# A change to a kernel

A Trainium2 kernel in raw Bass. Each change is traced through the code before it is run; then its result is given, and at the end why.

## The inputs

The reference program's inputs, by name, type and shape:

~~~text
x: float32 [128, 32, 512]
cond_128: float32 [128, 128]
L0_cond_W0: float32 [128, 128]
L0_cond_b0: float32 [128]
L0_cond_W1: float32 [128, 128]
L0_cond_b1: float32 [128]
L0_cond_W2: float32 [128, 8]
L0_cond_b2: float32 [8]
L0_cond_weight: float32 [8, 32, 32, 1]
L0_cond_bias_k: float32 [8, 32]
L0_ffn_W_base: float32 [512, 512]
L0_ffn_b_base: float32 [512]
L0_ffn_W_router: float32 [8, 512]
L0_ffn_b_router: float32 [8]
L0_ffn_lora_A: float32 [8, 512, 16]
L0_ffn_lora_B: float32 [8, 16, 512]
~~~

## The kernel

This version passes the check below.

~~~python
from contextlib import ExitStack
import concourse.bass as bass
from concourse import mybir
F32 = mybir.dt.float32
F32R = mybir.dt.float32r
U16 = mybir.dt.uint16
ALU = mybir.AluOpType
ACT = mybir.ActivationFunctionType
AX_X = mybir.AxisListType.X
LEAST = -3.4028235e38
P = 128
CH = 32
SPT = P // CH
E = 8
def adaln_ffn_program(nc: bass.Bass, x, cond, wk, proj, b_row, lora_b, consts, out):
    TOK, D = x.shape
    TILES = TOK // P
    C = D // P
    B = TOK // CH
    TERMS, GROUPS = 4, 3
    ROWS = CH * GROUPS
    K = CH // TERMS
    assert wk.shape[0] == ROWS
    HALF = (proj.shape[1] // C - P) // 2
    ER = lora_b.shape[0]
    R = ER // E
    BH, HH, EH = D // 2, ER // 2, E // 2
    assert HALF == BH + HH + EH and ER == P
    OG = P // CH
    NG = CH // OG
    EARLY = 8
    AHEAD = 6
    LAST = TILES - 1
    FIRST_TRANSPOSE_AT, TRANSPOSE_AT, LORA_AT, LATE_LORA_AT = 16, 12, 20, 18
    LATE = range(TILES - 4)
    BY_DMA = range(1, TILES - 4)
    SMALL = HALF - BH
    QUARTER = HALF // 2
    SIDE = QUARTER - SMALL
    BUFS = 3
    ctx = ExitStack()
    with ctx:
        def sb(name, shape, dt=F32):
            return ctx.enter_context(nc.sbuf_tensor(name, shape, dt))
        def sem(name):
            return ctx.enter_context(nc.semaphore(name))
        xs = sb("xs", [P, TILES + 1, D])
        mixm = sb("mixm", [P, TILES, P])
        agg_late = sb("agg_late", [P, NG, B - SPT * EARLY])
        y_hi = sb("y_hi", [P, 2, C, P], F32R)
        y_lo = sb("y_lo", [P, 2, C, P], F32R)
        proj_raw = sb("proj_raw", [P, C, 2 * HALF + P])
        proj_sum = sb("proj_sum", [P, 2, HALF])
        proj_sum_b = sb("proj_sum_b", [P, 2, HALF])
        v0 = sb("v0", [P, 2, HALF])
        proj_hi = sb("proj_hi", [P, C, 2, HALF], F32R)
        proj_lo = sb("proj_lo", [P, C, 2, HALF], F32R)
        lb_raw = sb("lb_raw", [P, D])
        lb_hi = sb("lb_hi", [P, 2 * D], F32R)
        lb_lo = sb("lb_lo", [P, 2 * D], F32R)
        csum_all = sb("csum", [P, 2 * (HALF + SMALL)])
        ones = sb("ones", [P, P])
        ones8 = sb("ones8", [P, E])
        b_base = sb("b_base", [P, D])
        ab_row = sb("ab_row", [P, 2, D])
        warm = sb("warm", [P, 1])
        cond_sb = sb("cond_sb", [P, cond.shape[1]])
        const_sb = sb("const_sb", [P, consts.shape[1]])
        wk_raw = sb("wk_raw", [ROWS, wk.shape[1]])
        wk_signed = sb("wk_signed", [ROWS, wk.shape[1]], F32R)
        wk_terms = sb("wk_terms", [ROWS, wk.shape[1]], F32R)
        h0 = sb("h0", [P, B])
        h1 = sb("h1", [P, B])
        lg = sb("lg", [B, K])
        nmx = sb("nmx", [B, 1])
        esum = sb("esum", [B, 1])
        rsum = sb("rsum", [B, 1])
        att = sb("att", [B, 2 * GROUPS, 2, K], F32R)
        attT = sb("attT", [ROWS, B], F32R)
        abias = sb("abias", [P, TILES, 1])
        zb = sb("zb", [P, TILES, E])
        tau = sb("tau", [P, 2])
        hb = sb("hb", [P, 2, ER])
        g = sb("g", [P, 2, ER])
        g_parts = sb("g_parts", [P, 2, 2, ER], U16)
        gT_parts = sb("gT_parts", [P, 2, 2, P], U16)
        gT = sb("gT", [P, 2, P])
        gT_hi = sb("gT_hi", [P, 2, P], F32R)
        gT_lo = sb("gT_lo", [P, 2, P], F32R)
        at = 0
        def columns(n, tile):
            nonlocal at
            at += n
            return tile[:, at - n:at]
        embT, w0, b0, w1, w2, b2, b_router, b1, sign, is_lo = (columns(n, cond_sb) for n in (B, P, 1, P, K, K, E, 1, 1, 1))
        at = 0
        ident, inv_k = (columns(n, const_sb) for n in (P, E))
        ps_y_all = ctx.enter_context(nc.psum_tensor("ps_y", [P, 2, 512], F32))
        ps_o_all = ctx.enter_context(nc.psum_tensor("ps_o", [P, 2 * BUFS, 512], F32))
        ps_o_flat = ps_o_all[:, :, :].rearrange("p b n -> p (b n)")
        def ps_y(p):
            return ps_y_all[:, p, :].rearrange("p (c n) -> p c n", c=C)
        def ps_out(t):
            b = 2 * (t % BUFS)
            return ps_o_all[:, b:b + 2, :]
        def ps_half(t, h):
            return ps_out(t)[:, h, SMALL * (1 - h):SMALL * (1 - h) + HALF]
        def ps_base(t):
            return ps_out(t)[:, :, SMALL:HALF]
        def ps_small(t):
            b = 2 * (t % BUFS) * 512 + HALF
            return ps_o_flat[:, b:b + 2 * (512 - HALF)].rearrange("p (h n) -> p h n", h=2)[:, :, 0:SMALL]
        def ps_gT(t):
            return ps_out(t)[:, 1, HALF:HALF + P]
        csum_base = csum_all[:, :].rearrange("p (h n) -> p h n", h=2)[:, :, 0:BH]
        csum_small = csum_all[:, BH:BH + 2 * SMALL].rearrange("p (h n) -> p h n", h=2)
        def raw(c):
            return proj_raw[:, c, 0:2 * HALF].rearrange("p (h n) -> p h n", h=2)
        def route_scratch(bank, first):
            return [bank[:, first + n * E:first + (n + 1) * E] for n in range(5)]
        ps_mid_last, ps_outer_last = ps_out(LAST)[:, 0, 0:HALF], ps_out(LAST)[:, 1, 0:HALF]
        ps_small_last = ps_mid_last[:, SIDE:SIDE + 2 * SMALL].rearrange("p (h n) -> p h n", h=2)
        ps_mid_base = ps_out(LAST)[:, 0, 0:2 * (HALF - SIDE)].rearrange("p (h n) -> p h n", h=2)[:, :, 0:SIDE]
        ps_outer_base = ps_outer_last.rearrange("p (h n) -> p h n", h=2)
        ps_gT_last = ps_y_all[:, LAST % 2, 256:256 + P]
        ps_scratch_last = ps_out(LAST)[:, 0, :]
        def mid(row):
            return row[:, QUARTER:QUARTER + 2 * SIDE].rearrange("p (h n) -> p h n", h=2)
        def outer(row):
            return row[:, 0:2 * (D - QUARTER)].rearrange("p (h n) -> p h n", h=2)[:, :, 0:QUARTER]
        ps_h0, ps_h1, ps_lg = ps_y_all[:, 0, 0:B], ps_y_all[:, 1, 0:B], ps_y_all[:, 0, 128:128 + K]
        ps_ex = ps_y_all[:, 0, 136:136 + K]
        ps_attT, ps_abias = ps_y_all[0:ROWS, 1, 128:128 + B], ps_y_all[:, 0, 256:256 + B]
        ps_warm = ps_o_all[:, 3, 0:2 * P]
        ps_csum = ps_o_all[:, 2:4, 0:HALF]
        ps_csum_base = ps_o_flat[:, 2 * 512:2 * 512 + 2 * (512 + SMALL)].rearrange("p (h n) -> p h n", h=2)[:, :, 0:BH]
        ps_csum_small = ps_o_flat[:, 2 * 512 + BH:3 * 512 + BH].rearrange("p (h n) -> p h n", h=2)[:, :, 0:SMALL]
        ps_agg = ps_o_all[:, 4:6, :].rearrange("p c (g b) -> p (c g) b", b=B)
        cond_in, wk_in = sem("cond_in"), sem("wk_in")
        b_row_in, const_in, lb_in = sem("b_row_in"), sem("const_in"), sem("lb_in")
        proj_in = [sem(f"proj_in{c}") for c in range(C)]
        x_in = [sem(f"x_in{t}") for t in range(TILES)]
        warm_set, warmed, stored, ones_set, ones8_set = (sem(n) for n in ("warm_set", "warmed", "stored", "ones_set", "ones8_set"))
        h0_mm, h0_done, h1_mm, h1_done, lg_mm = (sem(n) for n in ("h0_mm", "h0_done", "h1_mm", "h1_done", "lg_mm"))
        soft, exp_done, att_done = sem("soft"), sem("exp_done"), sem("att_done")
        att_mm, attT_done, abias_mm, abias_done = (sem(n) for n in ("att_mm", "attT_done", "abias_mm", "abias_done"))
        agg_mm, mixm_zeroed, mixm_act, mixm_dve = (sem(n) for n in ("agg_mm", "mixm_zeroed", "mixm_act", "mixm_dve"))
        agg_act, agg_dve = sem("agg_act"), sem("agg_dve")
        proj_hi_done = [sem(f"proj_hi_done{c}") for c in range(C)]
        csum_mm, wk_split = sem("csum_mm"), sem("wk_split")
        csum_small_done, csum_base_done = sem("csum_small_done"), sem("csum_base_done")
        proj_added, proj_added_b, proj_sum_done = sem("proj_added"), sem("proj_added_b"), sem("proj_sum_done")
        v0_mm, v0_done = sem("v0_mm"), sem("v0_done")
        proj_lo_done = [sem(f"proj_lo_done{c}") for c in range(C)]
        lb_hi_done, lb_lo_done = sem("lb_hi_done"), sem("lb_lo_done")
        zb_part, zb_done = sem("zb_part"), sem("zb_done")
        x_ab_done, x_sum_done, ab_row_done = sem("x_ab_done"), sem("x_sum_done"), sem("ab_row_done")
        y_mm, y_hi_done, y_lo_done = sem("y_mm"), sem("y_hi_done"), sem("y_lo_done")
        proj_mm, g_done, gT_mm, gT_hi_done, gT_lo_done = (sem(n) for n in ("proj_mm", "g_done", "gT_mm", "gT_hi_done", "gT_lo_done"))
        parted, gT_in, joined = sem("parted"), sem("gT_in"), sem("joined")
        z_done, zs_done, cs_done, tau_done, wgt_done = (sem(n) for n in ("z_done", "zs_done", "cs_done", "tau_done", "wgt_done"))
        out_mm, out_done = sem("out_mm"), sem("out_done")
        half_mm, half_done = sem("half_mm"), sem("half_done")
        mid_mm, mid_done, outer_mm, outer_done = (sem(n) for n in ("mid_mm", "mid_done", "outer_mm", "outer_done"))
        def late_mix(copy, j, s):
            q = slice(CH * s, CH * s + CH)
            return copy(mixm[q, EARLY:TILES, q].rearrange("p t (g j) -> p j t g", j=OG)[:, j],
                        agg_late[CH * j:CH * j + CH].rearrange("p g (t s) -> p s t g", s=SPT)[:, s])
        x_t = x.rearrange("(t p) d -> t p d", p=P)
        out_t = out.rearrange("(t p) d -> t p d", p=P)
        block = ctx.enter_context(nc.Block())
        @block.sync
        def _(sp):
            def load(t):
                sp.dma_start(xs[:, t, :], x_t[t]).then_inc(x_in[t], 16)
            def store(t):
                sp.wait_ge(out_done, t + 1)
                sp.dma_start(out_t[t], xs[:, t, :]).then_inc(stored, 16)
            w = proj.shape[1] // C
            def load_proj(c):
                sp.dma_start(proj_raw[:, c, :], proj[:, c * w:(c + 1) * w]).then_inc(proj_in[c], 16)
            sp.dma_start(cond_sb[:, :], cond).then_inc(cond_in, 16)
            load_proj(0)
            sp.dma_start(wk_raw[:, :], wk).then_inc(wk_in, 16)
            load_proj(1)
            sp.dma_start(const_sb[:, :], consts).then_inc(const_in, 16)
            load_proj(2)
            load_proj(3)
            load(1)
            load(2)
            sp.dma_start(lb_raw[:, :], lora_b).then_inc(lb_in, 16)
            load(0)
            sp.dma_start(b_base[:, :], b_row.broadcast_to([P, D])).then_inc(b_row_in, 16)
            for t in range(3, AHEAD):
                load(t)
            for t in range(LAST - 1):
                if t + AHEAD < TILES:
                    load(t + AHEAD)
                store(t)
            xs_last = xs[:, LAST:TILES + 1, :].rearrange("p t d -> p (t d)")
            sp.wait_ge(mid_done, 1)
            sp.dma_start(mid(out_t[LAST]), mid(xs_last)).then_inc(stored, 16)
            row = out_t[LAST].rearrange("p (h n) -> p h n", h=2)
            sp.wait_ge(outer_done, 1)
            sp.dma_start(row[:, 0, 0:QUARTER], outer(xs_last)[:, 0]).then_inc(stored, 16)
            sp.wait_ge(half_done, 1)
            sp.dma_start(out_t[LAST - 1][:, 0:BH], xs[:, LAST - 1, 0:BH]).then_inc(stored, 16)
            sp.wait_ge(stored, 16 * (TILES + 3))
        @block.gpsimd
        def _(pool):
            nc.gpsimd.memset(warm[:, :], 0.0).then_inc(warm_set, 1)
            nc.gpsimd.memset(ones[:, :], 1.0).then_inc(ones_set, 1)
            nc.gpsimd.memset(ones8[:, :], 1.0).then_inc(ones8_set, 1)
            nc.gpsimd.memset(mixm[:, 0:EARLY, :], 0.0).then_inc(mixm_zeroed, 1)
            nc.gpsimd.memset(mixm[:, EARLY:TILES, :], 0.0).then_inc(mixm_zeroed, 1)
            def residual(t):
                if t == 0:
                    pool.wait_ge(x_in[0], 16)
                else:
                    pool.wait_ge(y_mm, t)
                pool.wait_ge(ab_row_done, t + 1)
                nc.gpsimd.tensor_tensor(xs[:, t, :], xs[:, t, :], ab_row[:, t % 2, :], ALU.add).then_inc(x_ab_done, 1)
                pool.wait_ge(b_row_in, 16)
                pool.wait_ge(x_ab_done, t + 1)
                nc.gpsimd.tensor_tensor(xs[:, t, :], xs[:, t, :], b_base[:, :], ALU.add).then_inc(x_sum_done, 1)
            def lo_proj(c):
                pool.wait_ge(proj_hi_done[c], 1)
                nc.gpsimd.tensor_tensor(proj_lo[:, c, :, :], raw(c), proj_hi[:, c, :, :].bitcast(F32),
                                        ALU.subtract).then_inc(proj_lo_done[c], 1)
            pool.wait_ge(wk_split, 2)
            pool.wait_ge(proj_in[0], 16)
            pool.wait_ge(proj_in[1], 16)
            nc.gpsimd.tensor_tensor(proj_sum[:, :, :], raw(0), raw(1), ALU.add).then_inc(proj_added, 1)
            pool.wait_ge(proj_added, 1)
            pool.wait_ge(proj_added_b, 1)
            for h in range(2):
                nc.gpsimd.tensor_tensor(proj_sum[:, h, :], proj_sum[:, h, :], proj_sum_b[:, h, :],
                                        ALU.add).then_inc(proj_sum_done, 1)
            def router_bias(tiles, done):
                n = len(range(TILES)[tiles])
                for h in range(2):
                    zh = zb[:, tiles, EH * h:EH * h + EH]
                    nc.gpsimd.tensor_tensor(zh, abias[:, tiles, :].broadcast_to([P, n, EH]),
                                            csum_small[:, h, HH:SMALL].unsqueeze(1).broadcast_to([P, n, EH]),
                                            ALU.mult).then_inc(zb_part, 1)
                pool.wait_ge(zb_part, 2 * done)
                nc.gpsimd.tensor_tensor(zb[:, tiles, :], zb[:, tiles, :], b_router.unsqueeze(1).broadcast_to([P, n, E]),
                                        ALU.add).then_inc(zb_done, 1)
            lo_proj(1)
            lo_proj(2)
            pool.wait_ge(abias_done, SPT)
            pool.wait_ge(csum_small_done, 1)
            pool.wait_ge(cond_in, 16)
            router_bias(slice(0, EARLY), 1)
            lo_proj(3)
            residual(0)
            residual(1)
            router_bias(slice(EARLY, TILES), 2)
            for t in range(2, TILES):
                residual(t)
        @block.scalar
        def _(act):
            def hi_y(t):
                act.wait_ge(y_mm, t)
                nc.scalar.copy(y_hi[:, t % 2, :, :], ps_y(t % 2)).then_inc(y_hi_done, 1)
            def hi_proj(c):
                act.wait_ge(proj_in[c], 16)
                nc.scalar.copy(proj_hi[:, c, :, :], raw(c)).then_inc(proj_hi_done[c], 1)
            def scale_csum(t):
                if t >= 2:
                    act.wait_ge(x_ab_done, t - 1)
                nc.scalar.activation(ab_row[:, t % 2, :].rearrange("p (h n) -> p h n", h=2), csum_base,
                                     ACT.Copy, scale=abias[:, t, :]).then_inc(ab_row_done, 1)
            def hi_gT(t, ps, count):
                act.wait_ge(gT_mm, count if t < BY_DMA[0] else count - len(BY_DMA))
                nc.scalar.copy(gT_hi[:, t % 2, :], ps).then_inc(gT_hi_done, 1)
            def part_g(t):
                p, n = t % 2, t - BY_DMA[0] + 1
                act.wait_ge(g_done, t + 1)
                nc.scalar.copy(g_parts[:, p, :, :], g[:, p, :].bitcast(U16).rearrange("p (n h) -> p h n", h=2)).then_inc(parted, 1)
                act.wait_ge(parted, n)
                act.dma_start_transpose(gT_parts[:, p, :, :], g_parts[:, p, :, :].rearrange("p h n -> p (h n)")).then_inc(gT_in, 16)
            def join_g(t):
                p, n = t % 2, t - BY_DMA[0] + 1
                act.wait_ge(gT_in, 16 * n)
                nc.scalar.copy(gT[:, p, :].bitcast(U16).rearrange("p (n h) -> p h n", h=2), gT_parts[:, p, :, :]).then_inc(joined, 1)
                act.wait_ge(joined, n)
                nc.scalar.copy(gT_hi[:, p, :], gT[:, p, :]).then_inc(gT_hi_done, 1)
            def lay_out_mix(tiles, pairs):
                for j, s in pairs:
                    q = slice(CH * s, CH * s + CH)
                    cp = nc.scalar.copy(mixm[q, tiles, q].rearrange("p t (g j) -> p j t g", j=OG)[:, j],
                                        ps_agg[CH * j:CH * j + CH].rearrange("p g (t s) -> p s t g", s=SPT)[:, s, tiles])
                return cp
            act.wait_ge(warm_set, 1)
            nc.scalar.activation(warm[:, :], warm[:, :], ACT.Gelu).then_inc(warmed, 1)
            act.wait_ge(cond_in, 16)
            act.wait_ge(h0_mm, 1)
            nc.scalar.activation(h0[:, :], ps_h0, ACT.Gelu, bias=b0).then_inc(h0_done, 1)
            act.wait_ge(h1_mm, 1)
            nc.scalar.activation(h1[:, :], ps_h1, ACT.Gelu, bias=b1).then_inc(h1_done, 1)
            act.wait_ge(warmed, 1)
            nc.scalar.activation(warm[:, :], warm[:, :], ACT.Exp).then_inc(warmed, 1)
            act.wait_ge(soft, 2)
            nc.scalar.activation(ps_ex, lg[:, :], ACT.Exp, bias=nmx[:, :],
                                 accum_out=esum[:, :]).then_inc(exp_done, 1)
            for c in range(1, C - 1):
                hi_proj(c)
            quadrants = [(j, s) for j in range(OG // 2) for s in range(SPT)]
            act.wait_ge(agg_mm, 1)
            act.wait_ge(mixm_zeroed, 1)
            lay_out_mix(slice(0, EARLY), quadrants).then_inc(mixm_act, 1)
            for h in range(2):
                act.wait_ge(v0_mm, h + 1)
                nc.scalar.copy(v0[:, h, :], ps_out(0)[:, h, 0:HALF]).then_inc(v0_done, 1)
            hi_proj(C - 1)
            hi_y(1)
            act.wait_ge(csum_small_done, 1)
            nc.scalar.copy(csum_base, ps_csum_base).then_inc(csum_base_done, 1)
            act.wait_ge(abias_done, SPT)
            act.wait_ge(csum_base_done, 1)
            scale_csum(0)
            act.wait_ge(lb_in, 16)
            nc.scalar.copy(lb_hi[:, 0:D], lb_raw[:, :]).then_inc(lb_hi_done, 1)
            hi_y(2)
            late = slice(0, P // 2)
            nc.scalar.copy(agg_late[late], ps_agg[late, :, SPT * EARLY:]).then_inc(agg_act, 1)
            hi_gT(0, ps_gT(0), 1)
            scale_csum(1)
            act.wait_ge(mixm_zeroed, 2)
            act.wait_ge(agg_act, 1)
            for t in range(1, LAST - 1):
                hi_y(t + 2)
                if t - 1 in BY_DMA:
                    join_g(t - 1)
                if t in BY_DMA:
                    part_g(t)
                scale_csum(t + 1)
                if t not in BY_DMA:
                    hi_gT(t, ps_gT(t), t + 1)
                if t <= 4:
                    for j, s in quadrants[2 * t - 2:2 * t]:
                        cp = late_mix(nc.scalar.copy, j, s)
                    if t == 4:
                        cp.then_inc(mixm_act, 1)
            scale_csum(LAST)
            hi_gT(LAST, ps_gT_last, LAST)
            hi_gT(LAST - 1, ps_gT(LAST - 1), TILES)
            row = out_t[LAST].rearrange("p (h n) -> p h n", h=2)
            xs_last = xs[:, LAST:TILES + 1, :].rearrange("p t d -> p (t d)")
            act.wait_ge(outer_done, 1)
            act.dma_start(row[:, 1, BH - QUARTER:BH], outer(xs_last)[:, 1]).then_inc(stored, 16)
            act.wait_ge(half_done, 2)
            act.dma_start(out_t[LAST - 1][:, BH:D], xs[:, LAST - 1, BH:D]).then_inc(stored, 16)
        @block.vector
        def _(dve):
            def lo_proj(c):
                dve.wait_ge(proj_hi_done[c], 1)
                nc.vector.tensor_tensor(proj_lo[:, c, :, :], raw(c), proj_hi[:, c, :, :].bitcast(F32),
                                        ALU.subtract).then_inc(proj_lo_done[c], 1)
            dve.wait_ge(proj_in[0], 16)
            nc.vector.tensor_copy(proj_hi[:, 0, :, :], raw(0)).then_inc(proj_hi_done[0], 1)
            lo_proj(0)
            dve.wait_ge(lg_mm, 1)
            dve.wait_ge(cond_in, 16)
            nc.vector.tensor_tensor(lg[:, :], ps_lg, b2, ALU.add).then_inc(soft, 1)
            dve.wait_ge(soft, 1)
            nc.vector.tensor_reduce(nmx[:, :], lg[:, :], AX_X, ALU.max, negate=True).then_inc(soft, 1)
            dve.wait_ge(wk_in, 16)
            nc.vector.tensor_scalar(wk_signed[:, :], wk_raw[:, :], sign[0:ROWS], None, ALU.mult).then_inc(wk_split, 1)
            dve.wait_ge(wk_split, 1)
            nc.vector.scalar_tensor_tensor(wk_terms[:, :], wk_raw[:, :], is_lo[0:ROWS], wk_signed[:, :].bitcast(F32),
                                           ALU.mult, ALU.add).then_inc(wk_split, 1)
            dve.wait_ge(exp_done, 1)
            nc.vector.reciprocal(rsum[:, :], esum[:, :]).then_inc(soft, 1)
            dve.wait_ge(soft, 3)
            att_hi, att_lo = att[:, :, 0, :], att[:, :, 1, :]
            ex = ps_ex.unsqueeze(1).broadcast_to([B, 2 * GROUPS, K])
            nc.vector.tensor_scalar(att_hi, ex, rsum[:, :], None, ALU.mult).then_inc(soft, 1)
            dve.wait_ge(soft, 4)
            nc.vector.scalar_tensor_tensor(att_lo, ex, rsum[:, :], att_hi.bitcast(F32),
                                           ALU.mult, ALU.subtract).then_inc(att_done, 1)
            dve.wait_ge(att_mm, 1)
            nc.vector.tensor_copy(attT[:, :], ps_attT).then_inc(attT_done, 1)
            dve.wait_ge(proj_in[2], 16)
            dve.wait_ge(proj_in[3], 16)
            nc.vector.tensor_tensor(proj_sum_b[:, :, :], raw(2), raw(3), ALU.add).then_inc(proj_added_b, 1)
            quadrants = [(j, s) for j in range(OG // 2, OG) for s in range(SPT)]
            def lay_out_mix(tiles, pairs):
                for j, s in pairs:
                    q = slice(CH * s, CH * s + CH)
                    cp = nc.vector.tensor_copy(mixm[q, tiles, q].rearrange("p t (g j) -> p j t g", j=OG)[:, j],
                                               ps_agg[CH * j:CH * j + CH].rearrange("p g (t s) -> p s t g", s=SPT)[:, s, tiles])
                return cp
            dve.wait_ge(agg_mm, 1)
            dve.wait_ge(mixm_zeroed, 1)
            lay_out_mix(slice(0, EARLY), quadrants).then_inc(mixm_dve, 1)
            dve.wait_ge(abias_mm, 1)
            for s in range(SPT):
                q = slice(CH * s, CH * s + CH)
                nc.vector.tensor_copy(abias[q, :, 0], ps_abias[q].rearrange("p (t s) -> p s t", s=SPT)[:, s]).then_inc(abias_done, 1)
            dve.wait_ge(csum_mm, 1)
            nc.vector.tensor_copy(csum_small, ps_csum_small).then_inc(csum_small_done, 1)
            def lo_y(t):
                dve.wait_ge(y_hi_done, t)
                nc.vector.tensor_tensor(y_lo[:, t % 2, :, :], ps_y(t % 2), y_hi[:, t % 2, :, :].bitcast(F32),
                                        ALU.subtract).then_inc(y_lo_done, 1)
            lo_y(1)
            dve.wait_ge(ones8_set, 1)
            dve.wait_ge(const_in, 16)
            def lo_gT(t, ps, count):
                dve.wait_ge(gT_hi_done, count)
                nc.vector.tensor_tensor(gT_lo[:, t % 2, :], ps, gT_hi[:, t % 2, :].bitcast(F32),
                                        ALU.subtract).then_inc(gT_lo_done, 1)
            def route(t, ps, scratch, count):
                p = t % 2
                z, zs, cs, tau_k, wgt = scratch
                dve.wait_ge(proj_mm, count)
                nc.vector.tensor_tensor(z.rearrange("p (h e) -> p h e", h=2), ps[:, :, HH:HH + EH],
                                        zb[:, t, :].rearrange("p (h e) -> p h e", h=2), ALU.add).then_inc(z_done, 1)
                nc.vector.scalar_tensor_tensor(hb[:, p, :].rearrange("p (h n) -> p h n", h=2), csum_small[:, :, 0:HH],
                                               abias[:, t, :], ps[:, :, 0:HH],
                                               ALU.mult, ALU.add)
                dve.wait_ge(z_done, count)
                nc.vector.max(zs, z).then_inc(zs_done, 1)
                dve.wait_ge(zs_done, count)
                nc.vector.tensor_tensor_scan(cs, ones8[:, :], zs, -1.0, ALU.mult, ALU.add).then_inc(cs_done, 1)
                dve.wait_ge(cs_done, count)
                nc.vector.tensor_tensor_reduce(tau_k, cs, inv_k, 1.0, LEAST, ALU.mult, ALU.max,
                                               tau[:, p:p + 1]).then_inc(tau_done, 1)
                dve.wait_ge(tau_done, count)
                nc.vector.tensor_scalar(wgt, z, tau[:, p:p + 1], 0.0,
                                        ALU.subtract, ALU.max).then_inc(wgt_done, 1)
                dve.wait_ge(wgt_done, count)
                nc.vector.tensor_tensor(g[:, p, :].rearrange("p (e r) -> p e r", e=E),
                                        hb[:, p, :].rearrange("p (e r) -> p e r", e=E),
                                        wgt.unsqueeze(2).broadcast_to([P, E, R]), ALU.mult).then_inc(g_done, 1)
            def finish(t):
                dve.wait_ge(x_sum_done, t + 1)
                dve.wait_ge(out_mm, t + 1)
                nc.vector.tensor_tensor(xs[:, t, :].rearrange("p (h n) -> p h n", h=2), ps_base(t),
                                        xs[:, t, :].rearrange("p (h n) -> p h n", h=2), ALU.add).then_inc(out_done, 1)
            for t in range(LAST - 1):
                if t in (0, EARLY):
                    dve.wait_ge(zb_done, 1 if t == 0 else 2)
                route(t, ps_small(t), route_scratch(ps_out(t)[:, 0, :], HALF + SMALL), t + 1)
                lo_y(t + 2)
                if t - 1 in BY_DMA:
                    lo_gT(t - 1, gT[:, (t - 1) % 2, :], t)
                if t == 0:
                    late = slice(P // 2, P)
                    nc.vector.tensor_copy(agg_late[late], ps_agg[late, :, SPT * EARLY:]).then_inc(agg_dve, 1)
                    lo_gT(0, ps_gT(0), 1)
                    dve.wait_ge(lb_hi_done, 1)
                    nc.vector.tensor_tensor(lb_lo[:, 0:D], lb_raw[:, :], lb_hi[:, 0:D].bitcast(F32),
                                            ALU.subtract).then_inc(lb_lo_done, 1)
                    dve.wait_ge(mixm_zeroed, 2)
                    dve.wait_ge(agg_dve, 1)
                elif t not in BY_DMA:
                    lo_gT(t, ps_gT(t), t + 1)
                elif t <= 4:
                    for j, s in quadrants[2 * t - 2:2 * t]:
                        cp = late_mix(nc.vector.tensor_copy, j, s)
                    if t == 4:
                        cp.then_inc(mixm_dve, 1)
                if t - 1 in LATE:
                    finish(t - 1)
                if t not in LATE and t < LAST - 2:
                    finish(t)
            route(LAST, ps_small_last, route_scratch(ps_scratch_last, HALF), LAST)
            route(LAST - 1, ps_small(LAST - 1), route_scratch(ps_out(LAST - 1)[:, 0, :], HALF + SMALL), TILES)
            lo_gT(LAST, ps_gT_last, LAST)
            finish(LAST - 2)
            lo_gT(LAST - 1, ps_gT(LAST - 1), TILES)
            xs_last = xs[:, LAST:TILES + 1, :].rearrange("p t d -> p (t d)")
            dve.wait_ge(x_sum_done, TILES)
            dve.wait_ge(mid_mm, 1)
            nc.vector.tensor_tensor(mid(xs_last), ps_mid_base, mid(xs_last), ALU.add).then_inc(mid_done, 1)
            dve.wait_ge(outer_mm, 1)
            nc.vector.tensor_tensor(outer(xs_last), ps_outer_base, outer(xs_last), ALU.add).then_inc(outer_done, 1)
            for h in range(2):
                dve.wait_ge(half_mm, h + 1)
                xh = xs[:, LAST - 1, h * BH:(h + 1) * BH]
                nc.vector.tensor_tensor(xh, ps_base(LAST - 1)[:, h], xh, ALU.add).then_inc(half_done, 1)
        @block.tensor
        def _(pe):
            one = nc.const_aps.tensor(1.0, [P, 1], mybir.dt.bfloat16)
            def keep_busy(n):
                for _ in range(n):
                    nc.tensor.matmul(ps_warm, one.broadcast_to([P, P]), one.broadcast_to([P, 2 * P]), start=True, stop=True)
            def first_tile(c, h):
                if h == 0:
                    pe.wait_ge(proj_in[c], 16)
                mm = nc.tensor.matmul(ps_out(0)[:, h, 0:HALF], proj_raw[:, c, 2 * HALF:], proj_raw[:, c, h * HALF:(h + 1) * HALF],
                                      start=(c == 0), stop=(c == C - 1), skip_group_check=True)
                if c == C - 1:
                    mm.then_inc(v0_mm, 1)
            keep_busy(12)
            pe.wait_ge(cond_in, 16)
            nc.tensor.matmul(ps_h0, w0, embT, start=True, stop=True).then_inc(h0_mm, 1)
            keep_busy(3)
            pe.wait_ge(h0_done, 1)
            nc.tensor.matmul(ps_h1, w1, h0[:, :], start=True, stop=True).then_inc(h1_mm, 1)
            first_tile(0, 0)
            pe.wait_ge(h1_done, 1)
            nc.tensor.matmul(ps_lg, h1[:, :], w2, start=True, stop=True).then_inc(lg_mm, 1)
            first_tile(0, 1)
            first_tile(1, 0)
            first_tile(1, 1)
            pe.wait_ge(att_done, 1)
            pe.wait_ge(const_in, 16)
            nc.tensor.transpose(ps_attT, att[:, :, :, :].bitcast(F32).rearrange("p g n k -> p (g n k)"), ident).then_inc(att_mm, 1)
            first_tile(2, 0)
            def aggregate(n, ps):
                q, at = slice(n // 4 * CH, n // 4 * CH + CH), n % 4 * P
                return nc.tensor.matmul(ps, wk_terms[q, at:at + P], attT[q, :], start=True, stop=True)
            pe.wait_ge(attT_done, 1)
            pe.wait_ge(wk_split, 2)
            aggregate(NG, ps_abias).then_inc(abias_mm, 1)
            for n in range(NG):
                mm = aggregate(n, ps_agg[:, n, :])
            mm.then_inc(agg_mm, 1)
            first_tile(2, 1)
            for h in range(2):
                first_tile(3, h)
            pe.wait_ge(ones_set, 1)
            for h in range(2):
                pe.wait_ge(proj_sum_done, h + 1)
                mm = nc.tensor.matmul(ps_csum[:, h, :], ones[:, :], proj_sum[:, h, :], start=True, stop=True)
            mm.then_inc(csum_mm, 1)
            def mix_chunk(t, c, ps):
                return nc.tensor.matmul(ps[:, c, :], xs[:, t, c * P:(c + 1) * P], mixm[:, t, :], start=True, stop=True)
            def mix(t):
                pe.wait_ge(x_in[t], 16)
                for c in range(C):
                    mm = mix_chunk(t, c, ps_y(t % 2))
                mm.then_inc(y_mm, 1)
            def project(t, first, last):
                for m in range(first, last):
                    c, n, h = m // 6, m % 6 // 2, m % 2
                    a, b = ((y_hi, proj_hi), (y_hi, proj_lo), (y_lo, proj_hi))[n]
                    if t == 1 and m % 6 == 0:
                        pe.wait_ge(proj_hi_done[c], 1)
                        pe.wait_ge(proj_lo_done[c], 1)
                    mm = nc.tensor.matmul(ps_half(t, h), a[:, t % 2, c, :], b[:, c, h, :],
                                          start=(m < 2), stop=(m >= 6 * C - 2), skip_group_check=True)
                return mm
            def transpose_g(t, ps, count, start=False):
                pe.wait_ge(g_done, count)
                nc.tensor.matmul(ps, g[:, t % 2, :], ident, is_transpose=True, start=start, stop=True,
                                 skip_group_check=True).then_inc(gT_mm, 1)
            def lora_half(t, h):
                for n, (a, b) in enumerate(((gT_hi, lb_hi), (gT_hi, lb_lo), (gT_lo, lb_hi))):
                    mm = nc.tensor.matmul(ps_base(t)[:, h], a[:, t % 2, :], b[:, h * BH:(h + 1) * BH],
                                          start=False, stop=(n == 2), skip_group_check=True)
                return mm
            def lora_out(t):
                pe.wait_ge(gT_lo_done, t + 1)
                lora_half(t, 0)
                lora_half(t, 1).then_inc(out_mm, 1)
            pe.wait_ge(mixm_act, 1)
            pe.wait_ge(mixm_dve, 1)
            mix(1)
            pe.wait_ge(v0_done, 2)
            for h in range(2):
                mm = nc.tensor.matmul(ps_half(0, h), mixm[:, 0, :], v0[:, h, :], start=True, stop=True,
                                      skip_group_check=True)
            mm.then_inc(proj_mm, 1)
            pe.wait_ge(abias_done, SPT)
            mix(2)
            for t in range(1, LAST - 1):
                pe.wait_ge(y_lo_done, t)
                if t == 1:
                    pe.wait_ge(csum_small_done, 1)
                    pe.wait_ge(csum_base_done, 1)
                if t == 2:
                    pe.wait_ge(agg_act, 1)
                    pe.wait_ge(agg_dve, 1)
                if t >= BUFS:
                    pe.wait_ge(out_done, t - BUFS + 1)
                at = FIRST_TRANSPOSE_AT if t == 1 else TRANSPOSE_AT
                project(t, 0, at)
                if t - 1 not in BY_DMA:
                    transpose_g(t - 1, ps_gT(t - 1), t)
                project(t, at, LATE_LORA_AT)
                if t == 2:
                    pe.wait_ge(lb_lo_done, 1)
                if t - 2 in LATE:
                    lora_out(t - 2)
                project(t, LATE_LORA_AT, LORA_AT)
                if t - 1 not in LATE:
                    lora_out(t - 1)
                project(t, LORA_AT, 6 * C).then_inc(proj_mm, 1)
                if t + 2 == EARLY:
                    pe.wait_ge(mixm_act, 2)
                    pe.wait_ge(mixm_dve, 2)
                mix(t + 2)
            pe.wait_ge(y_lo_done, LAST - 1)
            pe.wait_ge(out_done, LAST - BUFS)
            project(LAST - 1, 0, 3 * C)
            transpose_g(LAST - 2, ps_gT(LAST - 2), LAST - 1)
            def project_last(cols, ps, first, last):
                for m in range(first, last):
                    c, (a, b) = m // 3, ((y_hi, proj_hi), (y_hi, proj_lo), (y_lo, proj_hi))[m % 3]
                    quarters = b[:, c, :, :].rearrange("p h n -> p (h n)").rearrange("p (q n) -> p q n", q=4)
                    mm = nc.tensor.matmul(ps, a[:, LAST % 2, c, :], quarters[:, cols, :], start=(m == 0),
                                          stop=(m == 3 * C - 1), skip_group_check=True)
                return mm
            def lora_last(ps, cols):
                for n, (a, b) in enumerate(((gT_hi, lb_hi), (gT_hi, lb_lo), (gT_lo, lb_hi))):
                    mm = nc.tensor.matmul(ps, a[:, LAST % 2, :], cols(b), start=False, stop=(n == 2), skip_group_check=True)
                return mm
            MID, OUTER = slice(1, 3), slice(0, 4, 3)
            pe.wait_ge(y_lo_done, LAST)
            pe.wait_ge(out_done, LAST - BUFS + 1)
            project_last(MID, ps_mid_last, 0, 3 * C).then_inc(proj_mm, 1)
            project(LAST - 1, 3 * C, 6 * C).then_inc(proj_mm, 1)
            lora_out(LAST - 2)
            transpose_g(LAST, ps_gT_last, LAST, start=True)
            project_last(OUTER, ps_outer_last, 0, 7)
            transpose_g(LAST - 1, ps_gT(LAST - 1), TILES)
            project_last(OUTER, ps_outer_last, 7, 10)
            pe.wait_ge(gT_lo_done, LAST)
            lora_last(ps_mid_base, mid).then_inc(mid_mm, 1)
            project_last(OUTER, ps_outer_last, 10, 3 * C)
            lora_last(ps_outer_base, outer).then_inc(outer_mm, 1)
            pe.wait_ge(gT_lo_done, TILES)
            for h in range(2):
                lora_half(LAST - 1, h).then_inc(half_mm, 1)
def kernel(x, cond_128, L0_cond_W0, L0_cond_b0, L0_cond_W1, L0_cond_b1, L0_cond_W2, L0_cond_b2, L0_cond_weight,
           L0_cond_bias_k, L0_ffn_W_base, L0_ffn_b_base, L0_ffn_W_router, L0_ffn_b_router, L0_ffn_lora_A,
           L0_ffn_lora_B):
    import numpy as np
    import concourse.bacc as bacc
    from concourse.bass_utils import run_bass_kernel_spmd
    x = np.asarray(x)
    S, ch, D = x.shape
    _, _, R = L0_ffn_lora_A.shape
    K = L0_cond_W2.shape[1]
    wbT = np.asarray(L0_ffn_W_base).T.reshape(D, 2, D // 2)
    la = np.asarray(L0_ffn_lora_A).transpose(1, 0, 2).reshape(D, 2, E * R // 2)
    wrT = np.asarray(L0_ffn_W_router).T.reshape(D, 2, E // 2)
    x0T = x.reshape(S * ch, D)[:128].T
    halves = [np.concatenate([wbT[:, 0], la[:, 0], wrT[:, 0]], axis=1), np.concatenate([la[:, 1], wrT[:, 1], wbT[:, 1]], axis=1)]
    proj = np.concatenate(halves, axis=1)
    proj = np.concatenate([proj, x0T], axis=1).reshape(D // 128, 128, -1).transpose(1, 0, 2).reshape(128, -1)
    def rows(v):
        return np.repeat(np.asarray(v)[None], 128, axis=0)
    is_lo = (np.arange(128) // (2 * K) % 2).astype(np.float32)[:, None]
    sign = 1 - 2 * is_lo
    cond = np.concatenate([np.asarray(cond_128).T, np.asarray(L0_cond_W0), np.asarray(L0_cond_b0)[:, None],
                           np.asarray(L0_cond_W1), np.asarray(L0_cond_W2), rows(L0_cond_b2), rows(L0_ffn_b_router),
                           np.asarray(L0_cond_b1)[:, None], sign, is_lo], axis=1)
    wk = np.concatenate([np.asarray(L0_cond_weight).reshape(K, -1)] + [np.asarray(L0_cond_bias_k)] * (128 // ch), axis=1)
    wk = np.concatenate([wk, np.zeros((K, 3 * 128), wk.dtype)], axis=1)
    wk = np.repeat(wk.reshape(K, 3, -1).transpose(1, 0, 2)[:, None], 32 // K, axis=1).reshape(96, -1)
    b_row = np.asarray(L0_ffn_b_base)[None]
    lora_b = np.asarray(L0_ffn_lora_B).reshape(E * R, D)
    consts = np.zeros((128, 128 + E), np.float32)
    consts[:, :128] = np.eye(128, dtype=np.float32)
    consts[:, 128:] = np.float32(1.0) / np.arange(1, E + 1, dtype=np.float32)
    arrays = {"x_in_dram": x.reshape(S * ch, D), "cond_dram": cond, "wk_dram": wk, "proj_dram": proj,
              "b_row_dram": b_row, "lora_b_dram": lora_b, "consts_dram": consts}
    arrays = {n: np.ascontiguousarray(a) for n, a in arrays.items()}
    nc = bacc.Bacc("TRN2", target_bir_lowering=False, num_devices=1)
    args = [nc.dram_tensor(n, a.shape, mybir.dt.from_np(a.dtype), kind="ExternalInput").ap() for n, a in arrays.items()]
    args.append(nc.dram_tensor("out_dram", (S * ch, D), F32, kind="ExternalOutput").ap())
    adaln_ffn_program(nc, *args)
    r = run_bass_kernel_spmd(nc, [arrays], core_ids=[0])
    return r.results[0]["out_dram"].reshape(S, ch, D)
~~~

## The check

Each version is built for the chip and then run in the instruction-level simulator with its race detector on. The run must end, and the outputs must be finite and agree with the reference within bounds. A version can fail by a data race, a semaphore race, a deadlock, NaN or inf, wrong values, a read of memory that it has not written, or a refusal by the build. The simulator fills memory that was never written with NaN and refuses most reads of bytes that still belong to an earlier tile.

## Change 1, to the kernel above

~~~diff
--- before.py
+++ after.py
@@ -31,9 +31,9 @@
     EARLY = 8
     AHEAD = 6
     LAST = TILES - 1
-    FIRST_TRANSPOSE_AT, TRANSPOSE_AT, LORA_AT, LATE_LORA_AT = 16, 12, 20, 18
-    LATE = range(TILES - 4)
-    BY_DMA = range(1, TILES - 4)
+    FIRST_TRANSPOSE_AT, TRANSPOSE_AT, LATE_LORA_AT = 16, 12, 18
+    LATE = range(TILES - 2)
+    BY_DMA = range(1, TILES - 2)
     SMALL = HALF - BH
     QUARTER = HALF // 2
     SIDE = QUARTER - SMALL
@@ -333,17 +333,15 @@
                 hi_y(t + 2)
                 if t - 1 in BY_DMA:
                     join_g(t - 1)
-                if t in BY_DMA:
-                    part_g(t)
+                part_g(t)
                 scale_csum(t + 1)
-                if t not in BY_DMA:
-                    hi_gT(t, ps_gT(t), t + 1)
                 if t <= 4:
                     for j, s in quadrants[2 * t - 2:2 * t]:
                         cp = late_mix(nc.scalar.copy, j, s)
                     if t == 4:
                         cp.then_inc(mixm_act, 1)
             scale_csum(LAST)
+            join_g(LAST - 2)
             hi_gT(LAST, ps_gT_last, LAST)
             hi_gT(LAST - 1, ps_gT(LAST - 1), TILES)
             row = out_t[LAST].rearrange("p (h n) -> p h n", h=2)
@@ -456,8 +454,6 @@
                                             ALU.subtract).then_inc(lb_lo_done, 1)
                     dve.wait_ge(mixm_zeroed, 2)
                     dve.wait_ge(agg_dve, 1)
-                elif t not in BY_DMA:
-                    lo_gT(t, ps_gT(t), t + 1)
                 elif t <= 4:
                     for j, s in quadrants[2 * t - 2:2 * t]:
                         cp = late_mix(nc.vector.tensor_copy, j, s)
@@ -465,8 +461,6 @@
                         cp.then_inc(mixm_dve, 1)
                 if t - 1 in LATE:
                     finish(t - 1)
-                if t not in LATE and t < LAST - 2:
-                    finish(t)
             route(LAST, ps_small_last, route_scratch(ps_scratch_last, HALF), LAST)
             route(LAST - 1, ps_small(LAST - 1), route_scratch(ps_out(LAST - 1)[:, 0, :], HALF + SMALL), TILES)
             lo_gT(LAST, ps_gT_last, LAST)
@@ -587,18 +581,16 @@
                     pe.wait_ge(lb_lo_done, 1)
                 if t - 2 in LATE:
                     lora_out(t - 2)
-                project(t, LATE_LORA_AT, LORA_AT)
-                if t - 1 not in LATE:
-                    lora_out(t - 1)
-                project(t, LORA_AT, 6 * C).then_inc(proj_mm, 1)
+                project(t, LATE_LORA_AT, 6 * C).then_inc(proj_mm, 1)
                 if t + 2 == EARLY:
                     pe.wait_ge(mixm_act, 2)
                     pe.wait_ge(mixm_dve, 2)
                 mix(t + 2)
             pe.wait_ge(y_lo_done, LAST - 1)
             pe.wait_ge(out_done, LAST - BUFS)
-            project(LAST - 1, 0, 3 * C)
-            transpose_g(LAST - 2, ps_gT(LAST - 2), LAST - 1)
+            project(LAST - 1, 0, 6)
+            lora_out(LAST - 3)
+            project(LAST - 1, 6, 3 * C)
             def project_last(cols, ps, first, last):
                 for m in range(first, last):
                     c, (a, b) = m // 3, ((y_hi, proj_hi), (y_hi, proj_lo), (y_lo, proj_hi))[m % 3]
~~~

### Trace

1. The diff, hunk by hunk.
- Constants: `LORA_AT` goes. `LATE` becomes `range(TILES - 2)` and `BY_DMA` becomes `range(1, TILES - 2)`.
- ScalarE loop: `part_g(t)` runs on every trip and `hi_gT(t, ps_gT(t), t + 1)` goes. After the loop comes `join_g(LAST - 2)`. Touched: `g_parts`, `gT_parts`, `gT`, `gT_hi`, `parted`, `gT_in`, `joined`, `gT_hi_done`.
- VectorE, first hunk: the `elif t not in BY_DMA` branch with `lo_gT(t, ps_gT(t), t + 1)` goes (`gT_lo`, `gT_lo_done`).
- VectorE, second hunk: `finish(t)` for tiles outside `LATE` goes (`out_done`).
- TensorE loop: `lora_out(t - 1)` goes, and the two tail `project` calls merge.
- TensorE tail: `transpose_g(LAST - 2, ...)` goes, and `lora_out(LAST - 3)` enters between the `project(LAST - 1, ...)` parts (`gT_mm`, `out_mm`).

2. Sizes. `ps_agg` regroups 1024 columns into groups of B, and NG = 32 / 4 = 8, so B = 128, TILES = 32, LAST = 31. `ps_y` holds C = 4 chunks of 128. Now `LATE` = 0..29 and `BY_DMA` = 1..29, with length 29. The engine loops `range(1, LAST - 1)` cover 1..29, and the VectorE loop covers 0..29. The arguments below need only the tail offsets.

3. Are the merged projections complete? A loop trip calls `project` for 0..at, at..18 and 18..24, with 6 * C = 24. The LAST - 1 tile gets 0..6, 6..12 and later 12..24. Every m occurs once, `start=(m < 2)` is first, and none of the tile's own LoRA matmuls precedes it in that bank pair. Complete.

4. ScalarE counts. `gT_hi_done`: `hi_gT(0)` gives 1. Trip t = 2 runs `join_g(1)`, giving 2. Trip 15 runs `join_g(14)`, giving 15. Trip 29 runs `join_g(28)`, giving 29. The new `join_g(29)` gives 30, and the two final `hi_gT` calls give 31 and 32. `gT_in` waits are 16 * n with n = t, and `part_g(29)` is the 29th transpose, so 464 is reachable.

5. Transpose counts. `hi_gT(31, ps_gT_last, 31)` waits for `gT_mm >= 31 - 29 = 2`; `hi_gT(30, ..., 32)` waits for 3. TensorE increments for tile 0, then tile 31, then tile 30: exactly 1, 2, 3. Those thresholds match the removed transposes.

6. Output counts. `lora_out(t - 2)` on trips 2..29 covers tiles 0..27. The added call does tile 28, and the existing `lora_out(LAST - 2)` does tile 29, so `out_mm` can reach 30. VectorE runs `finish(t - 1)` for 0..28 in the loop and `finish(29)` after it. `project(LAST - 1, ...)` needs `out_done >= 28`, from `finish(27)`, which needs `lora_out(27)` on TensorE trip 29. That is already issued. `project_last(MID, ...)` needs `out_done >= 29`, from `finish(28)`, which needs the added `lora_out(28)`. This precedes it on the queue. No cycle there.

7. VectorE counts. Does every tile get its `gT_lo`? `if t - 1 in BY_DMA: lo_gT(t - 1, ...)` gives tile 1 on trip 2, tile 14 on trip 15 and tile 28 on trip 29. With tile 0, `gT_lo_done` is 29 at loop exit. Tile 29 would need trip 30, which `range(LAST - 1)` does not have. The old code did it through the removed branch. After the loop the printed lines are `route(LAST, ...)`, `route(LAST - 1, ...)`, `lo_gT(LAST, ps_gT_last, LAST)`. The diff adds no call for tile 29; the line offsets between hunks (-6 before and at the next one) leave no room for an unseen insertion.

8. What does the missing increment hold up? TensorE, after both final `proj_mm` increments, executes `lora_out(LAST - 2)`, which waits `gT_lo_done >= 30`. The value is 29. The next possible increment is `lo_gT(LAST, ps_gT_last, LAST)`, which waits `gT_hi_done >= 31`. ScalarE reaches 30 with `join_g(29)`, and needs `hi_gT(LAST, ps_gT_last, LAST)` for 31. That waits for `gT_mm >= 2`, supplied by `transpose_g(LAST, ps_gT_last, LAST, start=True)`, which stands after `lora_out(LAST - 2)` on TensorE. TensorE waits on VectorE, VectorE on ScalarE, ScalarE on TensorE. The cycle closes.

9. Could another engine break it? `gT_lo_done` is incremented only in `lo_gT`, `gT_mm` only in `transpose_g`, and `gT_hi_done` only in `hi_gT` and `join_g`. The Trainium skill's PSUM page says MATMULs complete in program order, and nothing lets the transpose pass the queue's earlier wait. GpSimd and SP supply none of these three semaphores.

10. Reuse of `g[:, 1, :]`. `part_g(29)` reads it on ScalarE and `route(31)` writes it on VectorE. For earlier tiles `lo_gT(t)` waited for `gT_hi_done`, which follows the join and so the read, before `route(t + 2)`. Tile 29 has lost that. `route(31)` waits for `proj_mm >= 31`; the chain behind it reaches `hi_y(31)` and `join_g(28)`, both ahead of `part_g(29)` on ScalarE. Nothing printed orders the read before that write. In time they lie far apart: the read follows `route(29)` at once, while the write needs `finish(28)` and twelve more matmuls. It is an unordered pair, reachable before the stall, which a strict detector may report.

11. Reuse of `gT_hi[:, 1, :]` by `join_g(29)`. Its last reader is `lora_out(27)`, before `mix(31)`, and `hi_y(31)` waited `y_mm >= 31`. Closed by that wait.

12. Weighing. The absent `lo_gT(LAST - 2, ...)` leaves a three-engine cycle at `lora_out(LAST - 2)`, certain on every schedule. The same absence leaves one unordered reuse of `g`, less sure to be what is reported. The forecast is that the run stalls in the tail, with a data race as the second possibility.

Verdict before the run: it deadlocks (chance of passing: 2 in 100).

### Result

The version failed with a data race.

~~~text
RaceCondition: Single-core race (core 0)
WRITE(g) without proper synchronization with prior op READ(g) which is Activation instruction #204, but this WRITE is only synchronized with Activation instructions through #203.
Prior Instruction I-781 : ACT TensorCopy wait:S[g_done]>=30 out=[dt.uint16@g_parts_set+256:[[512, 128], [1, 256]]] in=[dt.uint16@g_set+256:[[512, 128], [1, 2], [2, 128]]]  update:S[parted]++1
Current Instruction I-1469 : DVE TensorTensor wait:S[wgt_done]>=31 out=[dt.float32@g_set+128:[[256, 128], [1, 128]]] in=[dt.float32@hb_set+128:[[256, 128], [1, 128]], dt.float32@ps_o_set+1380:[[3072, 128], [1, 8], [0, 16]]] op=AluOpType.mult  update:S[g_done]++1
~~~

## Trying a fix

Step 10 found this race: READ(g), I-781, is `part_g(29)`, and WRITE(g), I-1469, is `route(31)`, synchronized only through Activation #203, not #204. A repair must supply tile 29's `lo_gT` with count 30 before `route(LAST, ...)`; placed later, it would cure only step 8's stall.

~~~diff
--- before.py
+++ after.py
@@ -462,4 +462,5 @@
                 if t - 1 in LATE:
                     finish(t - 1)
+            lo_gT(LAST - 2, gT[:, (LAST - 2) % 2, :], LAST - 1)
             route(LAST, ps_small_last, route_scratch(ps_scratch_last, HALF), LAST)
             route(LAST - 1, ps_small(LAST - 1), route_scratch(ps_out(LAST - 1)[:, 0, :], HALF + SMALL), TILES)
~~~

The added call waits for `gT_hi_done >= 30`, set by `join_g(29)` after the read of `g`, so `route(31)` is ordered behind it. It also brings `gT_lo_done` to 30, which releases `lora_out(29)`. The new wait needs only `scale_csum(31)` and the 29th transpose, neither behind `route(31)`. `gT_lo` is free, because `finish(27)` waited for `lora_out(27)`. The remaining risk is a pair in the tail that the first report hid; a pass is likely. Chance of passing: 92 in 100.

The patched version passed the check.

The run confirms that tile 29's `lo_gT` placed before `route(31)` ends the race and lets the tail finish; the patched version was not run on a chip. The patch cures both faults, using a call the tail needed anyway. The "must" above was too strong: by the code, `dve.wait_ge(parted, 29)` before `route(31)` would also order the write, and the call could then stand between `route(31)` and `lo_gT(LAST, ...)`. It gives up an overlap: `route(31)` now waits for the 29th DMA transpose and `join_g(29)`, though its write of `g` needed only the copy in `part_g(29)` to be over.

## Why change 1 failed

The rule that decides, from the message and the code: a write must be ordered, by a wait or a chain of waits, after another engine's earlier read of the same bytes. VectorE's last relevant wait before the write was in `lo_gT(28)`, `gT_hi_done >= 29`, met by `join_g(28)`, which stands just ahead of `part_g(29)` on ScalarE.

In the passing kernel tile 29 was outside `BY_DMA`. `lo_gT(29)` waited `gT_hi_done >= 30`, behind the TensorE transpose that read `g`, before `route(31)`.

The Trainium skill's overview calls unsynchronised access by independent engines a real hazard.

On a chip. Here the read would probably finish long before the write (not run). The failing version would still hang on a chip by its code, since `lora_out(LAST - 2)` lacks its increment (not run). The patched version lacks both faults.

The trace in hindsight. Step 12 went wrong: it ranked the cycle "certain on every schedule" above a race "less sure to be what is reported". Step 10 had the exact pair, then weakened it with "In time they lie far apart". That assumed elapsed time matters to the detector. The message shows that it judges by which instructions a write is synchronised with, so the missing wait is as certain as the missing increment.

The order was also on the page. `route(LAST, ...)` needs `proj_mm >= 31`, given by `project_last(MID, ...)`. TensorE issues that before `lora_out(LAST - 2)`, where it stalls. VectorE reaches the write before its own stall at `lo_gT(LAST, ...)`. Step 10 even wrote "reachable before the stall", and step 12 dropped it.

The recount upholds 29 transposes, `gT_lo_done` at 29 against 30, and the three-engine cycle of step 8. By the code that cycle is a second fault, masked by the race report; no run showed it alone.

To carry over. When a change widens a pipelined range to its last tile, check that the trailing consumer's wait, which also protected buffer reuse, still runs before the next write of that parity, or that another wait orders the read before that write. If a race and a deadlock share that cause, rank the race first when both its instructions are reached before their own engines stall, giving no credit for distance in time.
